# A change to a kernel

A Trainium2 kernel in raw Bass. Each change is traced through the code before it is run; then its result is given, and at the end why.

## The inputs

The reference program's inputs, by name, type and shape:

~~~text
x: float32 [64, 64, 256]
ctx_512: float32 [64, 64, 64]
L0_attn_Wq: float32 [16, 256, 16]
L0_attn_bq: float32 [16, 16]
L0_attn_Wk: float32 [4, 256, 16]
L0_attn_bk: float32 [4, 16]
L0_attn_Wv: float32 [4, 256, 16]
L0_attn_bv: float32 [4, 16]
L0_xattn_Wc: float32 [256, 256]
L0_xattn_bc: float32 [256]
L0_ffn_gate_weight: float32 [64, 256]
L0_ffn_Wg: float32 [64, 176, 256]
L0_ffn_Wu: float32 [64, 176, 256]
L0_ffn_Wd: float32 [64, 256, 176]
L0_ffn_Sg: float32 [352, 256]
L0_ffn_Su: float32 [352, 256]
L0_ffn_Sd: float32 [256, 352]
~~~

## The kernel

This version passes the check below. Parts that the changes do not touch are left out, as marked.

~~~python
import concourse.bass as bass
from concourse import mybir
from contextlib import ExitStack
F32 = mybir.dt.float32
BF16 = mybir.dt.bfloat16
I32 = mybir.dt.int32
U32 = mybir.dt.uint32
ALU = mybir.AluOpType
ACT = mybir.ActivationFunctionType
AX = mybir.AxisListType
B, S, E = 64, 64, 256
H, G, D = 16, 4, 16
NT = B * S // 128
GT = 4
FIRST_ACT = 3
BY_POOL = 16 * (H // 2 - FIRST_ACT)
NG = NT // GT
GB = 2 * GT
TOK = 128 * GT
HH = H // 2
# ... lines 21 to 27 stand in the diff
MASKED = -1e30
NR = 3
NE, M = 64, 176
MH = M // 2
MS = 352
NGRP, TOPG, TOPK = 8, 3, 6
CAP = 96
MA, MB, MG = 128, M - 128, 16
EP = 8
EB = 2 * EP
OB = 8
XB = 6
NOKEY = float(2 ** 20)
BT = 4
NB = NT * 128 // BT // 2
GBL = TOK // BT
UNIT = 2 ** BT
ROUND = float(3 * 2 ** (22 + BT))
def due(value):
    return not isinstance(value, int) or value > 0
# ... lines 48 to 62 left out
class Ring:
    def __init__(self, uses):
        self.uses = uses
        self.at = {name: j for j, (name, _) in enumerate(uses)}
# ... lines 67 to 70 left out
    def saved(self, name):
        j = self.at[name]
        who = self.uses[j][1]
        return who, sum(w == who for _, w in self.uses[:j + 1])
    def emptied(self, name):
        j = self.at[name] - NR
        return self.saved(self.uses[j][0]) if j >= 0 else None
def pair_of(j):
    r, c, m = j // 4, j // 2 % 2, j % 2
    return 4 * c + 2 * r + m
def key_rows(g):
    h = (g - NG) // (NG // 2)
    return slice(NE * h, NE * (h + 1))
def weight_rows(g):
    h = 1 - (g - NG) // (NG // 2)
    return slice(NE * h, NE * (h + 1))
def half_blocks(g):
    i = (g - NG) % (NG // 2)
    return slice(GBL * i, GBL * (i + 1))
def half_cols(g):
    i = (g - NG) % (NG // 2)
    return slice(TOK * i, TOK * (i + 1))
def is_self(g):
    return 0 <= g < NG
def is_cross(g):
    return NG <= g < 2 * NG
def crossed(m):
    return NT <= m < 2 * NT
def routed(g):
# ... lines 100 to 106 stand in the diff
            uses += [(("TP0", m), "act"), (("TP1", m), "act")]
        if crossed(m - 2):
            uses.append((("WC", m - 2), "dve"))
        f = m + 1
        if f % 4 == 1:
            if is_self((f + 7) // 4):
                uses.append((("XT0", (f + 7) // 4), "act"))
            if is_self((f + 3) // 4):
                uses.append((("Q1", (f + 3) // 4), "act"))
            if is_cross((f + 3) // 4):
                uses.append((("XT1", (f + 3) // 4), "act"))
        elif f % 4 == 2:
            if is_self((f + 6) // 4):
                uses.append((("XT1", (f + 6) // 4), "act"))
            if is_self((f + 2) // 4):
                uses.append((("VT", (f + 2) // 4), "act"))
        elif f % 4 == 3:
            if 0 <= (f + 5) // 4 < 2 * NG:
                uses.append((("K", (f + 5) // 4), "act"))
        else:
            if is_self((f + 4) // 4):
                uses.append((("Q0", (f + 4) // 4), "act"))
            if is_cross((f + 4) // 4):
                uses.append((("XT0", (f + 4) // 4), "act"))
        if m % 4 == 1:
            if routed((m - 9) // 4):
                uses.append((("LT", (m - 9) // 4), "dve"))
            if routed((m - 13) // 4):
                uses.append((("WP", (m - 13) // 4), "dve"))
        elif m % 4 == 3:
            if routed((m - 7) // 4):
                uses += [(("XN0", (m - 7) // 4), "act"), (("XN1", (m - 7) // 4), "act")]
# ... lines 139 to 151 stand in the diff
    X, ident, ident_bf, mask, half_pow, zeros = (mem[k] for k in ("X", "ident", "ident_bf", "mask", "half_pow", "zeros"))
    xh, xhT, qT, kT, kbd, vT, vbd, ET, E_, mx, mv, st, rstd, nmr, rc, att, oT = (
        mem[k] for k in ("xh", "xhT", "qT", "kT", "kbd", "vT", "vbd", "ET", "E", "mx", "amv", "ast", "arstd", "nmr",
                         "rc", "att", "oT"))
    Sc, O, banks = mem["Sc"], mem["O"], mem["ring"]
    xnT, gate, desc, pack, logT, lg, m4, r4, sc, gs, gs2, g8, gm, tmp, tmp2, t8, wa, rmv, rst, rrstd, rnmr = (
        mem[k] for k in ("xnT", "gate", "desc", "pack", "logT", "lg", "m4", "r4", "sc", "gs", "gs2", "g8", "gm", "tmp",
                         "tmp2", "t8", "wa", "rmv", "rst", "rrstd", "rnmr"))
    s_in, s_x0, s_x, s_ctx, n_in, n_x = (w[k] for k in ("s_in", "s_x0", "s_x", "s_ctx", "n_in", "n_x"))
    s_st = sem("ln_stats")
    s_mv = sem("ln_meanvar")
    s_ve = sem("ln_vareps")
    s_pw = sem("ln_power")
    s_rs = sem("ln_rstd")
    s_xh = sem("ln_out")
    s_fill = sem("ring_filled")
    s_act = sem("ring_act")
    s_dve = sem("ring_dve")
    s_k = sem("keys_saved")
# ... lines 171 to 178 left out
    s_pv = sem("pv")
    s_rc = sem("recip")
# ... lines 181 to 186 left out
    s_rst = sem("route_stats")
    s_rmv = sem("route_meanvar")
# ... lines 189 to 194 left out
    s_kept = sem("kept_scores")
    s_scaled = sem("scaled_scores")
    s_m4 = sem("logit_max")
    s_ex = sem("logit_exp")
# ... lines 199 to 204 left out
    s_shu = sem("shared_up")
# ... lines 206 to 227 left out
    with nc.Block() as block:
        @block.sync
        def _(sp):
# ... lines 231 to 248 left out
            def late_inputs():
                sp.dma_start(w["wc_sb"][:], w["wc"].rearrange("(c p) n -> p c n", p=128)).then_inc(s_ctx, 16)
# ... lines 251 to 260 left out
            rows = w["rows"][0:NT * 128, :].rearrange("(g t p) e -> g p t e", p=128, t=GT)
# ... lines 262 to 270 left out
            for g in range(2 * NG):
# ... lines 272 to 280 left out
                if g == 1:
                    late_inputs()
                    sp.dma_start(w["rows"][NT * 128:, :], zeros[0:CAP, 0:E + NE]).then_inc(s_zd, 16)
# ... lines 284 to 300 left out
        def _(pe):
# ... lines 302 to 319 left out
            def keys(g):
                if is_self(g):
                    project(("K", g), lambda c: w["wkv_sb"][:, c, :], g)
                else:
                    out = empty_bank(("K", g))
                    if g == NG:
                        pe.wait_ge(s_ctx, 16 * 3)
                    pe.wait_ge(s_c2[g % 2], 48 * ((g - NG) // 2 + 1))
                    for u in range(2):
                        last = nc.tensor.transpose(out[:, 128 * u:128 * (u + 1)],
                                                   w["ctxA"][:, g % 2, 2 * u:2 * u + 2, :].rearrange("p t e -> p (t e)"),
                                                   ident[:])
                    last.then_inc(s_fill, 1)
# ... lines 333 to 373 left out
            def pv(m):
# ... lines 375 to 391 left out
            def out_t(m):
                out = empty_bank(("OT", m))
                pe.wait_ge(s_att, m + 1)
                for c in range(2):
                    last = nc.tensor.transpose(out[:, 128 * c:128 * (c + 1)],
                                               att[:, m % 2, 128 * c:128 * (c + 1)], ident[:])
                last.then_inc(s_fill, 1)
            def wc(m):
                out = empty_bank(("WC", m))
                pe.wait_ge(*saved(("OT", m)))
                for c in range(2):
                    last = nc.tensor.matmul(out[:, 0:E], oT[:, m % 2, c, :], w["wc_sb"][:, c, :],
                                            start=c == 0, stop=c == 1)
                last.then_inc(s_fill, 1)
            def xn_t(g):
                for c in range(2):
                    out = empty_bank((f"XN{c}", g))
                    for t in range(GT):
                        if c == 0:
                            pe.wait_ge(s_xn, GT * (g - NG) + t + 1)
                        last = nc.tensor.transpose(out[:, 128 * t:128 * (t + 1)],
                                                   xhT[:, g % 2, t // 2, 256 * (t % 2) + 128 * c:256 * (t % 2) + 128 * (c + 1)],
                                                   ident[:])
                    last.then_inc(s_fill, 1)
            def logits(g):
                out = empty_bank(("LP", g))
                pe.wait_ge(*saved(("XN1", g)))
                for c in range(2):
                    last = nc.tensor.matmul(out[0:NE, :], gate[:, c, :], xnT[:, c, TOK * (g - NG):TOK * (g - NG + 1)],
                                            start=c == 0, stop=c == 1)
                last.then_inc(s_fill, 1)
            def logits_t(g):
                out = empty_bank(("LT", g))
                pe.wait_ge(*saved(("LP", g)))
                for t in range(GT):
                    last = nc.tensor.transpose(out[:, NE * t:NE * (t + 1)], logT[:, 128 * t:128 * (t + 1)],
                                               ident[0:NE, 0:NE])
                last.then_inc(s_fill, 1)
            def weights_t(g):
                out = empty_bank(("WP", g))
                if g == NG:
                    pe.wait_ge(s_pk, 3 + BT)
                pe.wait_ge(s_te, 5 * (g - NG + 1))
                for t in range(GT):
                    last = nc.tensor.matmul(out[NE:128, 128 // BT * t:128 // BT * (t + 1)],
                                            wa[:, g % 2, t, key_rows(g)], pack[:], start=True, stop=True)
                last.then_inc(s_packed, 1)
                pe.wait_ge(s_wa, g - NG + 1)
                for t in range(GT):
                    last = nc.tensor.transpose(out[0:NE, 128 * t:128 * (t + 1)], wa[:, g % 2, t, weight_rows(g)], ident[:])
                last.then_inc(s_fill, 1)
            def shared_up(k):
                i, u = k // 6, k % 6
                (m0, n), half = MC[u // 2], u % 2
                if k == 0:
                    pe.wait_ge(s_shw, 48)
                    pe.wait_ge(s_sub, 2 * NT)
                if u == 0:
                    pe.wait_ge(*saved(("XN1", NG + i)))
                if k >= 4:
                    pe.wait_ge(s_shs, k - 3)
                for c in range(2):
                    at = half * MS + m0
                    last = nc.tensor.matmul(mem["banks"][(k + 2) % 4][0:n, :], mem["sgu"][:, c, at:at + n],
# ... lines 456 to 462 stand in the diff
                    scores(m + 2)
                if crossed(m - 2):
                    out_t(m - 2)
                if 0 <= m < 2 * NT:
                    probs_t(m)
                if crossed(m - 2):
                    wc(m - 2)
                f = m + 1
                if f % 4 == 1:
                    if is_self((f + 7) // 4):
                        xt((f + 7) // 4, 0)
                    if is_self((f + 3) // 4):
                        queries((f + 3) // 4, 1)
                    if is_cross((f + 3) // 4):
                        xt((f + 3) // 4, 1)
                elif f % 4 == 2:
                    if is_self((f + 6) // 4):
                        xt((f + 6) // 4, 1)
                    if is_self((f + 2) // 4):
                        values_t((f + 2) // 4)
                elif f % 4 == 3:
                    if 0 <= (f + 5) // 4 < 2 * NG:
                        keys((f + 5) // 4)
                else:
                    if is_self((f + 4) // 4):
                        queries((f + 4) // 4, 0)
                    if is_cross((f + 4) // 4):
                        xt((f + 4) // 4, 0)
                if m % 4 == 1:
                    if routed((m - 9) // 4):
                        logits_t((m - 9) // 4)
                    if routed((m - 13) // 4):
                        weights_t((m - 13) // 4)
                elif m % 4 == 3:
                    if routed((m - 7) // 4):
                        xn_t((m - 7) // 4)
# ... lines 499 to 506 stand in the diff
                act.wait_ge(s_rs, g + 1)
                if g >= 1:
                    act.wait_ge(s_fill, ring.filled((f"XT{t // 2}", g - 1)))
                nc.scalar.activation(xh[:, t, :], X[:, GT * (g % NG) + t, :], ACT.Identity,
                                     bias=nmr[:, g % 2, t:t + 1], scale=rstd[:, g % 2, t:t + 1]).then_inc(s_xh, 1)
            def xt(g, v):
                name = (f"XT{v}", g)
                act.wait_ge(s_fill, ring.filled(name))
                src = bank(name)[:].rearrange("p (t c q) -> p c t q", t=2, c=2)
                cols = slice(256 * v, 256 * (v + 1))
                if is_cross(g):
                    if v == 0:
                        act.wait_ge(s_sc, 4 * (g - 1))
                    nc.scalar.activation(qT[:, g % 2, :, cols].rearrange("p c (t q) -> p c t q", t=2), src,
                                         ACT.Identity, scale=SCALE).then_inc(s_act, 1)
                else:
                    nc.scalar.copy(xhT[:, g % 2, :, cols].rearrange("p c (t q) -> p c t q", t=2), src).then_inc(s_act, 1)
            def keys(g):
                name = ("K", g)
# ... lines 526 to 565 left out
            def out_t(m):
                name = ("OT", m)
                act.wait_ge(s_fill, ring.filled(name))
                nc.scalar.copy(oT[:, m % 2].rearrange("p c q -> p (c q)"), bank(name)[:, 0:E]).then_inc(s_act, 1)
# ... lines 570 to 577 left out
            def route_norm(g):
                act.wait_ge(s_rrs, g - NG + 1)
                if g >= NG + 2:
                    act.wait_ge(s_row[g % 2], 16 * ((g - NG) // 2))
                    act.wait_ge(s_fill, ring.filled(("XN1", g - 2)))
                else:
                    act.wait_ge(s_fill, ring.filled(("Q1", g - 2 if g - 2 < NG else NG - 1)))
                for t in range(GT):
                    nc.scalar.activation(xhT[:, g % 2, t // 2, 256 * (t % 2):256 * (t % 2 + 1)],
                                         X[:, GT * (g - NG) + t, :], ACT.Identity,
                                         bias=rnmr[:, g % 2, t:t + 1], scale=rrstd[:, g % 2, t:t + 1]).then_inc(s_xn, 1)
            def xn_t(g):
                for c in range(2):
                    name = (f"XN{c}", g)
                    act.wait_ge(s_fill, ring.filled(name))
                    nc.scalar.copy(xnT[:, c, TOK * (g - NG):TOK * (g - NG + 1)], bank(name)[:]).then_inc(s_act, 1)
            def logits(g):
                name = ("LP", g)
                act.wait_ge(s_fill, ring.filled(name))
                if g >= NG + 1:
                    act.wait_ge(s_fill, ring.filled(("LT", g - 1)))
                nc.scalar.copy(logT[:], bank(name)[0:NE, :]).then_inc(s_act, 1)
            def logit_exp(g):
                act.wait_ge(*saved(("LT", g)))
                nc.scalar.activation(lg[:], lg[:], ACT.Exp).then_inc(s_ex, 1)
            def weights_t(g):
                name = ("WP", g)
                act.wait_ge(s_fill, ring.filled(name))
                nc.scalar.copy(mem["wt"][weight_rows(g), half_cols(g)], bank(name)[0:NE, :]).then_inc(s_wk, 1)
            def exp(m):
                act.wait_ge(s_sub, m + 1)
                nc.scalar.activation(E_[:, m % 3, :], E_[:, m % 3, :], ACT.Exp).then_inc(s_exp, 1)
            def shared_save(k):
                n, half = MC[k // 2][1], k % 2
                act.wait_ge(s_shu, k + 1)
                nc.scalar.copy(mem["su" if half else "sg"][0:n, k // 2, :], mem["banks"][(k + 2) % 4][0:n, :]).then_inc(s_shs, 1)
# ... lines 614 to 620 stand in the diff
                    probs(m)
                if m % 4 == 2 and routed((m - 10) // 4):
                    logit_exp((m - 10) // 4)
                if m % 4 == 2 and routed((m - 6) // 4):
                    route_norm((m - 6) // 4)
                f = m + 1
                if f % 4 == 0 and is_self((f + 8) // 4):
                    normalize((f + 8) // 4, 0)
                    normalize((f + 8) // 4, 1)
                if f % 4 == 1 and is_self((f + 7) // 4):
                    normalize((f + 7) // 4, 2)
                    normalize((f + 7) // 4, 3)
                if f % 4 == 3 and is_cross((f + 5) // 4):
                    normalize((f + 5) // 4, 0)
                    normalize((f + 5) // 4, 1)
                if f % 4 == 0 and is_cross((f + 4) // 4):
                    normalize((f + 4) // 4, 2)
                    normalize((f + 4) // 4, 3)
                if f % 4 == 1:
                    if is_self((f + 7) // 4):
# ... lines 641 to 644 left out
                elif f % 4 == 3:
                    if 0 <= (f + 5) // 4 < 2 * NG:
                        keys((f + 5) // 4)
                if 0 <= m + 2 < 2 * NT:
                    exp(m + 2)
                if f % 4 == 1:
                    if is_self((f + 3) // 4):
                        queries((f + 3) // 4, 1)
                    if is_cross((f + 3) // 4):
                        xt((f + 3) // 4, 1)
                elif f % 4 == 2:
                    if is_self((f + 2) // 4):
                        values((f + 2) // 4)
                elif f % 4 == 0:
                    if is_self((f + 4) // 4):
                        queries((f + 4) // 4, 0)
                    if is_cross((f + 4) // 4):
                        xt((f + 4) // 4, 0)
                if m % 4 == 1:
                    if routed((m - 13) // 4):
                        weights_t((m - 13) // 4)
                elif m % 4 == 3:
                    if routed((m - 7) // 4):
                        xn_t((m - 7) // 4)
# ... lines 669 to 677 stand in the diff
                if g == 0 and t == 0:
                    dve.wait_ge(s_x0, 16)
                if g == 1 and t == 0:
                    dve.wait_ge(s_x, n_x)
                if is_cross(g) and t == 0:
                    dve.wait_ge(s_res, 4 * (g - NG) + 4)
                nc.vector.bn_stats(st[:, t, :], X[:, GT * (g % NG) + t, :]).then_inc(s_st, 1)
            def meanvar(g, t):
                if t == 0 and g >= 2:
                    dve.wait_ge(s_rs, g - 1)
                dve.wait_ge(s_st, 4 * g + t + 1)
                nc.vector.bn_aggr(mv[:, g % 2, t, :], st[:, t, :]).then_inc(s_mv, 1)
            def shift(m):
                dve.wait_ge(s_sc, m + 1)
                sc = Sc[m % 2][:].rearrange("p r (h k) -> p (r h) k", k=S)
                nc.vector.reduce_max(mx[:, m % 2, :], sc, AX.X).then_inc(s_mx, 1)
                if m >= 3:
                    dve.wait_ge(s_fill, ring.filled(("TP1", m - 3)))
                dve.wait_ge(s_mx, m + 1)
# ... lines 697 to 699 left out
            def recip(m):
                dve.wait_ge(s_pv, m + 1)
                o = O[:, 0:H * VW].rearrange("p (h v) -> p h v", v=VW)
                nc.vector.reciprocal(rc[:, m % 2, :], o[:, :, D]).then_inc(s_rc, 1)
            def output(m):
                o = O[:, 0:H * VW].rearrange("p (h v) -> p h v", v=VW)
                if crossed(m - 2):
                    dve.wait_ge(s_fill, ring.filled(("OT", m - 2)))
                elif m >= 2:
                    dve.wait_ge(s_res, m - 1)
                dve.wait_ge(s_rc, m + 1)
                nc.vector.tensor_tensor(att[:, m % 2, :].rearrange("p (h d) -> p h d", d=D), o[:, :, 0:D],
                                        rc[:, m % 2, :].unsqueeze(2).to_broadcast([128, H, D]),
                                        ALU.mult).then_inc(s_att, 1)
            def wc(m):
                name = ("WC", m)
                dve.wait_ge(s_fill, ring.filled(name))
                if m % GT == 0:
                    dve.wait_ge(s_b, m // GT - NG + 1)
                nc.vector.tensor_tensor(X[:, m - NT, :], bank(name)[:, 0:E], X[:, m - NT, :], ALU.add).then_inc(s_dve, 1)
            def route_stats(m):
                n = m - NT
                dve.wait_ge(s_dve, ring.saved(("WC", m))[1])
                nc.vector.bn_stats(rst[:, n % GT, :], X[:, n, :]).then_inc(s_rst, 1)
            def route_meanvar(m):
                n = m - NT
                if n % GT == 0 and n >= 2 * GT:
                    dve.wait_ge(s_rrs, n // GT - 1)
                dve.wait_ge(s_rst, n + 1)
                nc.vector.bn_aggr(rmv[:, n // GT % 2, n % GT, :], rst[:, n % GT, :]).then_inc(s_rmv, 1)
            def logits(g):
                i, name = g - NG, ("LT", g)
                dve.wait_ge(s_fill, ring.filled(name))
                lt = bank(name)[:, 0:GT * NE].rearrange("p (t e) -> p t e", e=NE)
                nc.vector.reduce_max(m4[:], lt, AX.X).then_inc(s_m4, 1)
                dve.wait_ge(s_m4, i + 1)
                nc.vector.tensor_tensor(lg[:], lt, m4[:].unsqueeze(2).to_broadcast([128, GT, NE]),
                                        ALU.subtract).then_inc(s_dve, 1)
            def groups(g):
                i = g - NG
                dve.wait_ge(s_ex, i + 1)
                if i >= 1:
                    dve.wait_ge(s_scaled, i)
                nc.vector.reduce_sum(r4[:], lg[:], AX.X).then_inc(s_sm, 1)
                nc.vector.reduce_max(gs[:], lg[:].rearrange("p t (g e) -> p (t g) e", e=NE // NGRP),
                                     AX.X).then_inc(s_sm, 1)
                dve.wait_ge(s_sm, 3 * i + 1)
                nc.vector.reciprocal(r4[:], r4[:]).then_inc(s_sm, 1)
                dve.wait_ge(s_sm, 3 * i + 3)
                for t in range(GT):
                    nc.vector.max(g8[:, t, :], gs[:, NGRP * t:NGRP * (t + 1)]).then_inc(s_g8, 1)
            def groups_kept(g):
                i = g - NG
                dve.wait_ge(s_g8, 5 * i + 4)
                nc.vector.memset(g8[:, :, TOPG:8], -1.0).then_inc(s_g8, 1)
                dve.wait_ge(s_g8, 5 * i + 5)
                for t in range(GT):
                    nc.vector.match_replace(gs2[:, NGRP * t:NGRP * (t + 1)], g8[:, t, :],
                                            gs[:, NGRP * t:NGRP * (t + 1)], -1.0).then_inc(s_gm, 1)
                dve.wait_ge(s_gm, 5 * i + 4)
                nc.vector.tensor_scalar(gm[:], gs2[:], 0.0, None, ALU.is_lt).then_inc(s_gm, 1)
            def experts(g):
                i = g - NG
                dve.wait_ge(s_kept, i + 1)
                for t in range(GT):
                    nc.vector.max(t8[:, t, :], tmp[:, t, :]).then_inc(s_t8, 1)
                dve.wait_ge(s_t8, 5 * i + 4)
                nc.vector.memset(t8[:, :, TOPK:8], -1.0).then_inc(s_t8, 1)
                dve.wait_ge(s_t8, 5 * i + 5)
                for t in range(GT):
                    nc.vector.match_replace(tmp2[:, t, :], t8[:, t, :], tmp[:, t, :], -1.0).then_inc(s_te, 1)
                dve.wait_ge(s_te, 5 * i + 4)
                if i >= 2:
                    dve.wait_ge(s_fill, ring.filled(("WP", g - 2)))
                    dve.wait_ge(s_wst[g % 2], 16 * (i // 2))
                nc.vector.tensor_scalar(wa[:, g % 2, :, key_rows(g)], tmp2[:], 0.0, None, ALU.is_lt).then_inc(s_te, 1)
            def keys(g):
                i, packed = g - NG, bank(("WP", g))[NE:128, 0:GBL]
                blk = mem["keys"][key_rows(g), half_blocks(g)]
                dve.wait_ge(s_packed, i + 1)
                nc.vector.scalar_tensor_tensor(out=blk, in0=packed, scalar=0.0, in1=desc[key_rows(g), half_blocks(g)],
                                               op0=ALU.is_gt, op1=ALU.mult).then_inc(s_blk, 1)
                dve.wait_ge(s_blk, i + 1)
# ... lines 783 to 789 stand in the diff
                if 0 <= m + 2 < 2 * NT:
                    shift(m + 2)
                f = m + 1
                gp, gx, t = (f + 12) // 4, (f + 9) // 4, f % 4
                if is_self(gp):
                    stats(gp, t)
                if is_cross(gx):
                    stats(gx, (f + 1) % 4)
                if crossed(m - 2):
                    wc(m - 2)
                if is_self(gp):
                    meanvar(gp, t)
                if is_cross(gx):
                    meanvar(gx, (f + 1) % 4)
                if crossed(m - 2):
                    route_stats(m - 2)
                if m % 4 == 1 and routed((m - 9) // 4):
                    logits((m - 9) // 4)
                if m % 4 == 1 and routed((m - 13) // 4):
                    keys((m - 13) // 4)
                if crossed(m - 2):
                    route_meanvar(m - 2)
                if m % 4 == 2 and routed((m - 10) // 4):
                    groups((m - 10) // 4)
                if m % 4 == 3 and routed((m - 11) // 4):
# ... lines 815 to 820 stand in the diff
                pool.wait_ge(s_mv, 4 * (g + 1))
                if g >= 2:
                    pool.wait_ge(s_xh, 4 * (g - 1))
                nc.gpsimd.tensor_scalar(rstd[:, g % 2, :], mv[:, g % 2, :, 1], EPS, None, ALU.add).then_inc(s_ve, 1)
                pool.wait_ge(s_ve, g + 1)
                nc.gpsimd.tensor_tensor(rstd[:, g % 2, :], rstd[:, g % 2, :], half_pow[:, 0:GT],
                                        ALU.pow).then_inc(s_pw, 1)
                pool.wait_ge(s_pw, 2 * g + 1)
                nc.gpsimd.tensor_tensor(nmr[:, g % 2, :], mv[:, g % 2, :, 0], rstd[:, g % 2, :],
                                        ALU.mult).then_inc(s_pw, 1)
                pool.wait_ge(s_pw, 2 * g + 2)
                nc.gpsimd.tensor_scalar(nmr[:, g % 2, :], nmr[:, g % 2, :], -1.0, None, ALU.mult).then_inc(s_rs, 1)
            def route_deviation(g):
                i, k = g - NG, g % 2
                pool.wait_ge(s_rmv, 4 * (i + 1))
                if i >= 2:
                    pool.wait_ge(s_xn, 4 * (i - 1))
                nc.gpsimd.tensor_scalar(rrstd[:, k, :], rmv[:, k, :, 1], EPS, None, ALU.add).then_inc(s_rve, 1)
                pool.wait_ge(s_rve, i + 1)
                nc.gpsimd.tensor_tensor(rrstd[:, k, :], rrstd[:, k, :], half_pow[:, 0:GT], ALU.pow).then_inc(s_rpw, 1)
                pool.wait_ge(s_rpw, 2 * i + 1)
                nc.gpsimd.tensor_tensor(rnmr[:, k, :], rmv[:, k, :, 0], rrstd[:, k, :], ALU.mult).then_inc(s_rpw, 1)
                pool.wait_ge(s_rpw, 2 * i + 2)
                nc.gpsimd.tensor_scalar(rnmr[:, k, :], rnmr[:, k, :], -1.0, None, ALU.mult).then_inc(s_rrs, 1)
            def keep(g):
                i = g - NG
                pool.wait_ge(s_gm, 5 * (i + 1))
                nc.gpsimd.tensor_tensor(tmp[:].rearrange("p t (g e) -> p (t g) e", e=NE // NGRP),
                                        lg[:].rearrange("p t (g e) -> p (t g) e", e=NE // NGRP),
                                        gm[:].unsqueeze(2).to_broadcast([128, GT * NGRP, NE // NGRP]),
                                        ALU.mult).then_inc(s_kept, 1)
                pool.wait_ge(s_kept, i + 1)
                nc.gpsimd.tensor_tensor(sc[:], tmp[:], r4[:].unsqueeze(2).to_broadcast([128, GT, NE]),
                                        ALU.mult).then_inc(s_scaled, 1)
            def weigh(g):
                i = g - NG
                pool.wait_ge(s_scaled, i + 1)
                pool.wait_ge(s_te, 5 * (i + 1))
                if i >= 2:
                    pool.wait_ge(s_wst[g % 2], 16 * (i // 2))
                nc.gpsimd.tensor_tensor(wa[:, g % 2, :, weight_rows(g)], sc[:], wa[:, g % 2, :, key_rows(g)],
                                        ALU.mult).then_inc(s_wa, 1)
# ... lines 863 to 886 left out
                nc.gpsimd.tensor_scalar(vbd[:, :, :, :, h, D], vbd[:, :, :, :, h, D], mem["halfmask"][:, h:h + 1], None,
                                        ALU.add).then_inc(s_clr, 1)
            deviation(1)
            pool.wait_ge(s_k, 1)
            first_keys(nc.gpsimd, FIRST_ACT, HH, s_kbf)
            nc.gpsimd.memset(kbd[1][:], 0.0).then_inc(s_clr, 1)
            def pack_matrix():
                for h in range(2):
                    if h == 0:
                        pool.wait_ge(s_res, 7)
                    else:
                        pool.wait_ge(s_pk, 1)
                    nc.gpsimd.iota(desc[NE * h:NE * (h + 1), :], pattern=[[-BT * UNIT, NB]],
                                   base=(NT * 128 - BT * NB * h) * UNIT, channel_multiplier=0,
                                   allow_small_or_imprecise_dtypes=True).then_inc(s_pk, 1)
                pool.wait_ge(s_pk, 2)
                nc.gpsimd.memset(pack[:], 0.0).then_inc(s_pk, 1)
                for i in range(BT):
                    pool.wait_ge(s_pk, i + 3)
# ... lines 906 to 912 stand in the diff
                if f % 4 == 3 and 2 <= (f + 9) // 4 < NG:
                    deviation((f + 9) // 4)
                if f % 4 == 2 and is_cross((f + 6) // 4):
                    deviation((f + 6) // 4)
                if f % 4 == 1 and is_cross((f + 3) // 4):
                    bias((f + 3) // 4)
                if m % 4 == 1 and routed((m - 5) // 4):
                    route_deviation((m - 5) // 4)
                if f % 4 == 2 and is_cross((f + 2) // 4):
                    values((f + 2) // 4)
                if m % 4 == 3 and routed((m - 11) // 4):
                    keep((m - 11) // 4)
                if m % 4 == 0 and routed((m - 12) // 4):
# ... lines 926 to 931 stand in the diff
        out += [("U", g, u) for u in range(6)] + [("D", g, t) for t in range(GT)]
    return out
def moe_phase(nc, ctx, mem, w):
    def sem(name):
        return ctx.enter_context(nc.semaphore(f"m_{name}"))
    X, ident, xnT, key, wt, kw, nz, outs, top1, low, left, cand, off, bits, top2, both, thr, top, tokf, slot, mark, lastk, sg, su, hT, sh, tokens, targets = (
        mem[k] for k in ("X", "ident", "xnT", "keys", "wt", "kw", "nz", "outs", "top1", "low", "left", "cand", "off", "bits", "top2", "both", "thr", "top", "tokf", "slot",
                         "mark", "lastk", "sg", "su", "hT", "sh", "tokens", "targets"))
    xg, xT, sil, hid, wcol, own, lastone, lastrow = (
        mem[k] for k in ("xg", "xT", "sil", "hid", "wcol", "own", "lastone", "lastrow"))
    lastsb = mem["lastsb"]
    P = mem["banks"]
    sgu, sd, wgu, wda, wdb = mem["sgu"], mem["sd"], w["wgu_sb"], w["wda_sb"], w["wdb_sb"]
    hidb, every = mem["hidb"], mem["every"]
    s_w, s_wd = w["s_w"], w["s_wd"]
    y0 = xnT[:].rearrange("p c n -> p (c n)").rearrange("p (g t e) -> p g t e", t=GT, e=E)
    wgu_words = wgu[:].rearrange("p j n -> p (j n)")
    free = [wgu_words[:, GT * E * g:GT * E * (g + 1)].rearrange("p (t e) -> p t e", e=E) for g in range(NG + 4)]
    y1 = free[0:NG]
    y0 = [y0[:, 0], y0[:, 1], free[NG], free[NG + 1], y0[:, 4], y0[:, 5], free[NG + 2], free[NG + 3]]
    hT3 = xnT[:, 0, 0:3 * TOK].rearrange("p (c n) -> p c n", n=TOK)
    tk = xnT[:, 1, 0:NT * 64]
    wgu_cols = [wgu[:, j, :].rearrange("p (c n) -> p c n", c=2) for j in range(EB)]
    sums = [y[0:NT * 128, :].rearrange("(g t p) e -> g p t e", p=128, t=GT) for y in w["sums"]]
# ... lines 956 to 964 left out
    def at_slot(e):
        return SLOTS.get(e)
    def ups(g, u):
        return 6 * g + u + 1 - SOON
# ... lines 969 to 1024 left out
    with nc.Block() as block:
# ... lines 1026 to 1258 left out
        def _(pool):
# ... lines 1260 to 1318 left out
            for m, fill in ((own, 0.0), (lastone, 1.0), (lastrow, float(NT * 128 + CAP - 1))):
# ... lines 1320 to 1333 left out
            nc.gpsimd.iota(tk, pattern=[[-UNIT, NT * 64]], base=NT * 128 * UNIT, channel_multiplier=0,
# ... lines 1335 to 1350 left out
        def _(dve):
# ... lines 1352 to 1379 left out
            def weigh(e):
                j = e % OB
                dve.wait_ge(s_d, e // 2 + 1)
                dve.wait_ge(s_wc, e + 1)
                if e >= OB:
                    dve.wait_ge(s_s[e % 2], 16 * ((e - OB) // 2 + 1))
                    dve.wait_ge(s_l[j], 16 * (e // OB))
                nc.vector.tensor_scalar(outs[:, j, :], DP[e % 2][0:CAP, 0:E], wcol[:, j:j + 1], None,
                                        ALU.mult).then_inc(s_o, 1)
# ... lines 1389 to 1440 left out
            nc.vector.tensor_scalar(thr[0:NE, :], top[NE:128, CAP - 2:CAP - 1], float(UNIT * NT * 64), None,
# ... lines 1442 to 1446 left out
            nc.vector.tensor_scalar(lastk[NE:128, 5:6], lastk[NE:128, 2:3], float(-UNIT * NT * 128),
# ... lines 1448 to 1458 left out
            nc.vector.tensor_scalar(tokf[NE:128, 0:CAP - 1], mark[NE:128, 0:CAP - 1], 1.0 / UNIT, float(NT * 128),
                                    ALU.mult, ALU.add)
            nc.vector.tensor_scalar(tokf[NE:128, CAP - 1:CAP], lastk[NE:128, 2:3], 1.0 / UNIT, float(NT * 128),
# ... lines 1462 to 1476 left out
            for e in range(NE + 2):
# ... lines 1478 to 1481 left out
                if e >= 3 and e % 2 == 1:
                    weigh(e - 3)
                    weigh(e - 2)
# ... lines 1485 to 1523 left out
def decoder_layer(nc, x, ctx_rows, wq, bq, wk, bk, wv, bv, wc, bc, gate, sgu, sd, wgu, wd, out):
    ctx = ExitStack()
    with ctx:
# ... lines 1527 to 1531 left out
        rows_d = nc.dram_tensor("rows_d", (NT * 128 + CAP, E + NE), F32, kind="Internal").ap()
        sums_d = [nc.dram_tensor(f"sum{k}_d", (NT * 128 + CAP, E), F32, kind="Internal").ap() for k in range(2)]
        lasts_d = nc.dram_tensor("lasts_d", (NE, E), F32, kind="Internal").ap()
        mem = {}
        mem["X"] = sb("X", [128, NT, E])
# ... lines 1537 to 1541 left out
        w = dict(gate=gate, x=x, ctx=ctx_rows, wq=wq, bq=bq, wk=wk, bk=bk, wv=wv, bv=bv, wc=wc, bc=bc, rows=rows_d,
                 sums=sums_d, lasts=lasts_d, wgu=wgu, wd=wd, sgu=sgu, sd=sd, out=out)
        mem["keys"] = sb("keys", [128, NB])
        mem["wt"] = sb("wt", [128, NT * 64])
        early = ExitStack()
        stack.append(early)
        mem["xnT"] = sb("xnT", [128, 2, NT * 128])
# ... lines 1549 to 1668 left out
def kernel(**inputs):
# ... lines 1670 to 1676 left out
    arrays = {
# ... lines 1678 to 1685 left out
        "wc": a["xattn_Wc"].T,
# ... lines 1687 to 1702 left out
~~~

## The check

Each version is built for the chip and then run in the instruction-level simulator with its race detector on. The run must end, and the outputs must be finite and agree with the reference within bounds. A version can fail by a data race, a semaphore race, a deadlock, NaN or inf, wrong values, a read of memory that it has not written, or a refusal by the build. The simulator fills memory that was never written with NaN and refuses most reads of bytes that still belong to an earlier tile. The race detector takes semaphore waits and drains, with what follows from them, as order. Queue order serves between TensorE's matmuls and transposes, except in the row-tile case below; on another engine it does not order a compute instruction's write after an earlier compute instruction's read, whatever the distance. It also counts as data races, when nothing orders them, two engines on one PSUM bank and 32-partition quadrant, reads included; two matmuls from different row tiles of one tiling mode into one bank and quadrant; and two Pool instructions in which different Q7 cores both read or both write the same 16 partitions, the cores being counted from each operand's start partition. A wait on an engine's compute instruction covers its earlier compute instructions. Most reads of SBUF or PSUM bytes last written under another tensor's name are refused, padding included.

## Change 1, to the kernel above

~~~diff
--- before.py
+++ after.py
@@ -21,7 +21,7 @@
 HQ = H // 4
 ZROW = (B * S + 96) * E // (128 * NG)
 NZ = 262
-FIRST, LAST = -13, 2 * NT + 10
+FIRST, END = -13, 2 * NT
 VW = D + 1
 SCALE = 0.25
 EPS = 1e-5
@@ -100,7 +100,7 @@
     return NG <= g < 2 * NG
 def ring_uses():
     uses = []
-    for m in range(FIRST, LAST):
+    for m in range(FIRST, END):
         if crossed(m - 2):
             uses.append((("OT", m - 2), "act"))
         if 0 <= m < 2 * NT:
@@ -139,13 +139,16 @@
         elif m % 4 == 0:
             if routed((m - 8) // 4):
                 uses.append((("LP", (m - 8) // 4), "act"))
+    last, g = END - 1, 2 * NG - 1
+    uses += [(("OT", last - 1), "act"), (("WC", last - 1), "dve"), (("OT", last), "act"), (("LP", g - 1), "act"),
+             (("WC", last), "dve"), (("LT", g - 1), "dve"), (("XN0", g), "act"), (("XN1", g), "act"),
+             (("WP", g - 2), "dve"), (("LP", g), "act"), (("LT", g), "dve"), (("WP", g - 1), "dve"), (("WP", g), "dve")]
     return uses
 GE = 4
 MC = [(0, 128), (128, 128), (256, MS - 256)]
-AT = {2 * NT + k: (k,) for k in range(8)} | {2 * NT + 8: (8, 9)}
 GS = 2
 SAVED = 6
-SOON = SAVED + 4
+SOON = SAVED
 def attention_phase(nc, ctx, mem, w):
     def sem(name):
         return ctx.enter_context(nc.semaphore(f"a_{name}"))
@@ -456,7 +459,7 @@
                                             xnT[:, c, TOK * i:TOK * (i + 1)], start=c == 0, stop=c == 1)
                 last.then_inc(s_shu, 1)
             pe.wait_ge(s_in, n_in)
-            for m in range(FIRST, LAST):
+            for m in range(FIRST, END):
                 if 0 <= m - 1 < 2 * NT:
                     pv(m - 1)
                 if 0 <= m + 2 < 2 * NT:
@@ -499,8 +502,26 @@
                 elif m % 4 == 0:
                     if routed((m - 8) // 4):
                         logits((m - 8) // 4)
-                for k in AT.get(m, ()):
-                    shared_up(k)
+            last, g = END - 1, 2 * NG - 1
+            pv(last)
+            out_t(last - 1)
+            wc(last - 1)
+            out_t(last)
+            logits(g - 1)
+            wc(last)
+            logits_t(g - 1)
+            shared_up(0)
+            shared_up(1)
+            xn_t(g)
+            weights_t(g - 2)
+            logits(g)
+            logits_t(g)
+            shared_up(2)
+            weights_t(g - 1)
+            shared_up(3)
+            shared_up(4)
+            weights_t(g)
+            shared_up(5)
         @block.scalar
         def _(act):
             def normalize(g, t):
@@ -614,7 +635,7 @@
             act.wait_ge(s_in, n_in)
             nc.scalar.mul(w["bqs_sb"][:], w["bq_sb"][:], SCALE).then_inc(s_bq, 1)
             act.wait_ge(s_bq, 1)
-            for m in range(FIRST, LAST):
+            for m in range(FIRST, END):
                 if crossed(m - 2):
                     out_t(m - 2)
                 if 0 <= m < 2 * NT:
@@ -669,9 +690,24 @@
                 elif m % 4 == 0:
                     if routed((m - 8) // 4):
                         logits((m - 8) // 4)
-                for k in AT.get(m - 1, ()):
-                    if k < SAVED:
-                        shared_save(k)
+            last, g = END - 1, 2 * NG - 1
+            out_t(last - 1)
+            out_t(last)
+            logits(g - 1)
+            logit_exp(g - 1)
+            route_norm(g)
+            xn_t(g)
+            logits(g)
+            shared_save(0)
+            logit_exp(g)
+            weights_t(g - 2)
+            shared_save(1)
+            shared_save(2)
+            weights_t(g - 1)
+            shared_save(3)
+            shared_save(4)
+            weights_t(g)
+            shared_save(5)
         @block.vector
         def _(dve):
             def stats(g, t):
@@ -783,7 +819,7 @@
                 if i < NG - 1:
                     dve.wait_ge(s_wk, i + 1)
                 nc.vector.tensor_tensor(blk, blk, packed, ALU.add).then_inc(s_dve, 1)
-            for m in range(FIRST, LAST):
+            for m in range(FIRST, END):
                 if 0 <= m - 1 < 2 * NT:
                     recip(m - 1)
                     output(m - 1)
@@ -815,6 +851,25 @@
                     groups_kept((m - 11) // 4)
                 if m % 4 == 0 and routed((m - 12) // 4):
                     experts((m - 12) // 4)
+            last, g = END - 1, 2 * NG - 1
+            recip(last)
+            output(last)
+            for m in (last - 1, last):
+                wc(m)
+                route_stats(m)
+                route_meanvar(m)
+            logits(g - 1)
+            experts(g - 2)
+            groups(g - 1)
+            groups_kept(g - 1)
+            experts(g - 1)
+            logits(g)
+            keys(g - 2)
+            groups(g)
+            groups_kept(g)
+            keys(g - 1)
+            experts(g)
+            keys(g)
         @block.gpsimd
         def _(pool):
             def deviation(g):
@@ -906,7 +961,7 @@
                     nc.gpsimd.affine_select(out=pack[:], in_=pack[:], compare_op=ALU.not_equal,
                                             fill=float(2 ** (BT - 1 - i)), base=-i, pattern=[[-BT, 128 // BT]],
                                             channel_multiplier=1).then_inc(s_pk, 1)
-            for m in range(FIRST, LAST):
+            for m in range(FIRST, END):
                 if m == 8:
                     pack_matrix()
                 f = m + 1
@@ -926,6 +981,13 @@
                     weigh((m - 12) // 4)
                 if 0 <= m - 1 < NT:
                     residual(m - 1)
+            g = 2 * NG - 1
+            route_deviation(g)
+            weigh(g - 2)
+            keep(g - 1)
+            weigh(g - 1)
+            keep(g)
+            weigh(g)
 def late_pieces():
     out = []
     for g in range(GE, NG):
~~~

### Trace

1. Hunks in order.
 - Constants: `LAST` (74) becomes `END = 2 * NT` = 64. `AT` goes and `SOON` falls from 10 to 6.
 - `ring_uses`: the loop stops at m = 63 and thirteen uses are appended for the three-bank ring.
 - PE, ACT, DVE and Pool: each loop stops at 63 and a hand-written tail follows. The tails touch the ring banks, `s_fill`, `s_act`, `s_dve`, `s_wk`, `s_packed`, `s_te`, `s_wa`, and `mem["banks"]` for `shared_up`.
 - SP has no loop over m, so nothing changes there.

2. Are all pieces of old m = 64..73 present? NT = 32, NG = 8, last = 63, g = 15.
 - PE had pv(63), OT/WC 62 and 63, logits 14 and 15, logits_t 14 and 15, weights_t 13, 14 and 15, and xn_t(15). All are in the tail.
 - ACT had logit_exp 14 and 15, route_norm(15), xn_t(15) and weights_t 13 to 15. All are present.
 - DVE had experts 13 to 15, groups 14 and 15, groups_kept 14 and 15, and keys 13 to 15; groups_kept(13) ran at m = 63. Nothing is missing.
 - Pool had route_deviation(15) from m = 65, keep 14 and 15, and weigh 13 to 15. Nothing is missing.

3. Does the PE order match the appended ring order? Number the uses: 0 OT62, 1 WC62, 2 OT63, 3 LP14, 4 WC63, 5 LT14, 6 XN0-15, 7 XN1-15, 8 WP13, 9 LP15, 10 LT15, 11 WP14, 12 WP15. PE fills out_t(62), wc(62), out_t(63), logits(14), wc(63), logits_t(14), xn_t(15), weights_t(13), logits(15), logits_t(15), weights_t(14), weights_t(15). The sequences agree, so the `s_fill` counts are right.

4. Does the ACT order match? The "act" uses are OT62, OT63, LP14, XN0-15, XN1-15, LP15. The ACT tail does out_t(62), out_t(63), logits(14), xn_t(15), logits(15). They agree. `weights_t` and `shared_save` increment `s_wk` and `s_shs`, not `s_act`.

5. Does the DVE order match? Let a be the `s_dve` value before WC62. `saved` counts `sum(w == who for _, w in self.uses[:j + 1])`, so WC62 is a+1, WC63 a+2, LT14 a+3, WP13 a+4, LT15 a+5, WP14 a+6, WP15 a+7. The DVE tail reads:
 `experts(g - 1)`
 `logits(g)`
 `keys(g - 2)`
 So logits(15) increments `s_dve` before keys(13) does. The value a+4 is produced by LT15's subtract, and a+5 by the closing `nc.vector.tensor_tensor(blk, blk, packed, ALU.add).then_inc(s_dve, 1)` of keys(13). The ring lists WP13 first, so two counts mean something else than their users assume.

6. Who waits for a+4? `emptied` gives the use at `self.at[name] - NR`. WP14 is use 11, and 11 - 3 = 8 is WP13, in the same one of three ring banks. The body of `empty_bank` is left out; the printed `emptied` gives (dve, a+4) as its condition. The wait is therefore met by logits(15), while keys(13) has yet to read WP13.

7. Can execution get that far?
 - PE fills LP15 after XN0-15 is saved and LT15 after XN1-15 is saved. Neither needs WP13 emptied.
 - weights_t(13) needs WP's predecessor LT14 (a+3), `s_te` 30 from experts(13), and `s_wa` 6 from Pool's weigh(13). Its predecessors are route_deviation(15), fed by route_meanvar(63), and the keep(13) of m = 63. All of these run.
 - DVE groups(14) needs `s_ex` 7 from ACT logit_exp(14), which waits a+3, already given. experts(14) waits keep(14), which follows weigh(13) on Pool.
 - ACT reaches logits(15) through route_norm(15) and xn_t(15). Its `s_row` stores are issued on SP lines left out, and those are not altered.
 So DVE logits(15) does execute.

8. The conflict itself. After logits(15), PE runs shared_up(2), which has no `s_shs` wait since k < 4, then weights_t(14). Its remaining wait before writing is `pe.wait_ge(s_te, 5 * (g - NG + 1))` = 35, reached by experts(14), which precedes logits(15). It then writes `out[NE:128, ...]` with four matmuls. Meanwhile DVE starts keys(13): `packed` is `bank(("WP", g))[NE:128, 0:GBL]` of the same bank, partitions 64 to 127, read by `scalar_tensor_tensor` after only `s_packed` ≥ 6, which weights_t(13) gave earlier. Does anything order that read against the PE write? PE's last DVE knowledge is the LT15 subtract, which precedes the read in DVE order. DVE's last PE knowledge is the LT15 fill, which precedes weights_t(14). Nothing orders them. The Trainium skill's PSUM page states that a TensorE write and a VectorE read on one bank and quadrant are not arbitrated by the hardware and raise a collision.

9. Who waits for a+5? ACT logit_exp(15): `act.wait_ge(*saved(("LT", g)))`. It needs the closing add of keys(13). That add sits behind `if i < NG - 1: dve.wait_ge(s_wk, i + 1)` with i = 5, so `s_wk` ≥ 6. weights_t(8..12) give five in the loop; the sixth comes from ACT weights_t(13), which stands after logit_exp(15) in the ACT tail. ACT waits on DVE and DVE waits on ACT: a cycle. After the clash of step 8, this stops the run on every schedule.

10. Which is met first? The first read of keys(13) is not behind the `s_wk` wait, and PE weights_t(14) depends on neither blocked engine before its matmuls. Both conflicting accesses execute before the queues go silent. A detector of unordered accesses sees the pair whichever comes first in time. The hang shows only when no engine can advance.

11. Remaining places.
 - shared_up(0..3) use `mem["banks"]` 2, 3, 0, 1 after `s_sub` 64; up(4) and up(5) wait for `s_shs` 1 and 2, from the saves of 2 and 3. Those saves' order on ACT is consistent, though everything past shared_save(0) is behind the cycle.
 - `SOON` = 6 makes `ups(1, 0)` = 1, so the six ups are consumed in the first phase. The lines that save the former four extra ups are left out.
 - lg: logits(15) overwrites it after experts(14) has waited on keep(14)'s `s_kept`. That closes.

12. Weighing. The swapped pair logits(15) and keys(13) against the ring order yields two faults: an unordered PE write over WP13's bank while DVE reads it, then a certain cycle between ACT logit_exp(15) and DVE keys(13). Both are certain from the printed lines; the race is met earlier in the run. The forecast is a data race, with the deadlock as the alternative report.

Verdict before the run: it fails with a data race (chance of passing: 3 in 100).

### Result

The version failed with a data race.

~~~text
RaceCondition: Single-core race (core 0)
WRITE(lg) without proper synchronization with prior op READ(lg) which is Pool instruction #193, but this WRITE is only synchronized with Pool instructions through #192.
Prior Instruction I-7072 :  PL TensorTensor wait:S[a_group_step]>=30 out=[dt.float32@tmp_set:[[256, 128], [1, 256]]] in=[dt.float32@lg_set:[[256, 128], [1, 256]], dt.float32@gm_set:[[32, 128], [1, 32], [0, 8]]] op=AluOpType.mult  update:S[a_kept_scores]++1
Current Instruction I-6574 : DVE TensorTensor wait:S[a_logit_max]>=7 out=[dt.float32@lg_set:[[256, 128], [1, 256]]] in=[dt.float32@ring2_set:[[512, 128], [1, 256]], dt.float32@m4_set:[[4, 128], [1, 4], [0, 64]]] op=AluOpType.subtract  update:S[a_ring_dve]++1
~~~

## Trying a fix

Pool's wait of 30 on a_group_step is 5 * (i + 1) with i = 5: keep(13) reading lg. The DVE line's a_logit_max wait of 7 is i + 1 with i = 6: the subtract of logits(14), writing lg. In the old loop experts(13), at m = 64, waited for s_kept 6 before logits(14) at m = 65. The new DVE tail puts logits(g - 1) first, so DVE knows Pool only through #192. The repair must restore that s_kept wait; swapping the calls does so without a new wait. Steps 5, 6 and 9 name the same slip at logits(15) and keys(13). The ring needs keys(13) first; its s_wk wait of 6 then needs ACT's weights_t(13) ahead of logit_exp(15). Both orders are mended too.

~~~diff
--- before.py
+++ after.py
@@ -700,6 +700,6 @@
             logits(g)
             shared_save(0)
+            weights_t(g - 2)
             logit_exp(g)
-            weights_t(g - 2)
             shared_save(1)
             shared_save(2)
@@ -859,11 +859,11 @@
                 route_stats(m)
                 route_meanvar(m)
+            experts(g - 2)
             logits(g - 1)
-            experts(g - 2)
             groups(g - 1)
             groups_kept(g - 1)
             experts(g - 1)
+            keys(g - 2)
             logits(g)
-            keys(g - 2)
             groups(g)
             groups_kept(g)
~~~

experts(13) gives DVE Pool's read before logits(14) writes. The s_dve order becomes LT14, WP13, LT15, WP14, WP15, as the ring lists it. keys(13) needs ACT weights_t(13), which needs only PE weights_t(13) and shared_up(0) besides earlier work, so no cycle is seen. WP14 then waits for both readers of WP13. The remaining risk is a left-out line of the later phase that rests on SOON, or a left-out store order; a pass is more likely than not. Chance of passing: 72 in 100.

The patched version passed the check.

The run confirms the three swaps together; none was tested alone, and the patched version was not run on a chip. The patch cures the fault and keeps the change; `logits(14)`'s maximum now also follows `experts(13)`. "must restore that s_kept wait" is too strong: `s_scaled` ≥ 6 also covers the read. "needs only PE weights_t(13) and shared_up(0)" is false: ACT `weights_t(13)` also follows ACT `logits(15)`, whose LP15 fill PE gives after `weights_t(13)`.

## Why change 1 failed

A write over bytes that another engine reads earlier must be ordered after that read, here by a wait or a chain of waits that covers it; this follows from the message and the code. The Trainium skill's overview says that unsynchronised concurrent access to the same memory is a real hazard, so a chip could form `tmp` from the wrong `lg`; how often is not run. Before the change the wait inside `experts` protected `lg`. What was left in front of the overwrite was `s_gm` from `groups_kept`, which starts the read and does not end it.

The trace in hindsight. The forecast was right, but by a wrong cause: the trace blamed WP13's bank, the message `lg`. Step 11 tested `lg` only for logits(15), where experts(14) does come first, and not for logits(14).

Step 11's "`s_shs` 1 and 2, from the saves of 2 and 3" holds for banks 2 and 3: they come from shared_save(0) and shared_save(1).

Steps 5, 6, 8 and 9 recount correctly: logits(15) gives a+4, and the cycle needs `s_wk` 6. No run reported that bank race or that deadlock, and step 6 also rests on the unseen `empty_bank`. By the printed lines the patched version has neither, since DVE runs `keys(g - 2)` before `logits(g)` and ACT runs `weights_t(g - 2)` before `logit_exp(g)`.

To carry over. When a loop's last trips are rewritten as a hand-ordered tail, check for each reused buffer, such as `lg`, every write against the earlier readers of those bytes on other engines, and find in the new order a wait, direct or through a chain, that covers them. The wait that the old order placed between them shows what may have been lost.
